# A change to a kernel

A Trainium2 kernel in raw Bass. Each change is traced through the code before it is run; then its result is given, and at the end why.

## The inputs

From the reference program:

~~~python
kernel_name = 'mk_early_fusion_d1_tok_img768_r4_eb64e7'
~~~

The reference program's inputs, by name, type and shape:

~~~text
x: float32 [32, 3, 64, 64]
txt: float32 [32, 128, 192]
L0_tok_ln_gamma: float32 [3840]
L0_tok_ln_beta: float32 [3840]
L0_tok_W: float32 [3840, 192]
L0_tok_b: float32 [192]
L0_attn_W_Q: float32 [12, 192, 64]
L0_attn_W_K: float32 [12, 192, 64]
L0_attn_W_V: float32 [12, 192, 64]
L0_attn_W_O: float32 [768, 192]
L0_ffn_Wr: float32 [192, 8]
L0_ffn_w1: float32 [8, 192, 768]
L0_ffn_b1: float32 [8, 768]
L0_ffn_w2: float32 [8, 768, 192]
L0_ffn_b2: float32 [8, 192]
~~~

## The kernel

This version passes the check below. Parts that the changes do not touch are left out, as marked.

~~~python
from contextlib import ExitStack
import concourse.bass as bass
from concourse import mybir
F32 = mybir.dt.float32
F16 = mybir.dt.float16
BF16 = mybir.dt.bfloat16
I32 = mybir.dt.int32
U32 = mybir.dt.uint32
ALU = mybir.AluOpType
ACT = mybir.ActivationFunctionType
X = mybir.AxisListType.X
P = 128
EPS = 1e-5
D = 192
NI, IT, TT = 32, 16, 128
SEQ = IT + TT
TOK = NI * SEQ
H, DH = 12, 64
HD = H * DH
NE, FF = 8, 768
CAP = int(TOK / NE * 1.5)
WC, EC, TC, ROW = D, D + 2, D + 3, D + 4
XP = 18
WS = 64.0
QS = 8.0
RS = 1024.0
NPAIR_A = 2
NPAIR = NPAIR_A + NI // 2
UNITS = 8
KB = [[(0, 0, 128)], [(128, 0, 64), (0, 64, 64)], [(64, 0, 128)]]
BLK = [P] * (CAP // P) + ([CAP % P] if CAP % P else [])
NB = len(BLK)
FB = CAP // P
HALF = CAP // 2
def head_of(pos):
    g, r = divmod(pos, 3)
    return 6 * (g // 2) + g % 2 + 2 * r
def build(nc, x, txt, gam, bet, wemb, bemb, wq, wk, wv, wo, wr, w1, b1, w2, b2, out):
    himg_d = nc.dram_tensor("himg_d", (NI * IT, D), F32, kind="Internal").ap()
    vimg_d = nc.dram_tensor("vimg_d", (NI * IT, 2, HD), F16, kind="Internal").ap()
    xg_d = nc.dram_tensor("xg_d", (NE * CAP, ROW), I32, kind="Internal").ap()
    with ExitStack() as ctx:
        def sb(name, shape, dt, c=ctx):
            return c.enter_context(nc.sbuf_tensor(name, shape, dt))
        def sem(name):
            return ctx.enter_context(nc.semaphore(name))
        def ps(name, shape, dt):
            return ctx.enter_context(nc.psum_tensor(name, shape, dt))
        ident = sb("ident", [P, P], F16)
# ... lines 50 to 52 left out
        tri = sb("tri", [P, P], F16)
        ones = sb("ones", [P, P], F16)
        rowmask = sb("rowmask", [P, 8, P], F16)
# ... lines 56 to 72 left out
        ops = ps("ops", [P, 512], F32)
        po = ps("po", [P, 512], F32)
        poh = po[:, :].bitcast(F16)
# ... lines 76 to 123 left out
        def load192(eng, dst, src, s):
            n = 0
            for b, parts in enumerate(KB):
                for r, p0, k in parts:
                    eng.dma_start(dst(b, p0, k), src(r, k)).then_inc(s, 16)
                    n += 1
            return n
        SPLITS = [(0, 0), (1, 1), (2, 0), (3, 1)]
        LDW = [16 * 6, 16 * 12, 16 * 6, 16 * (12 + 4)]
        def split_hi(a, n, what, place):
            a.wait_ge(ld_w[n], LDW[n])
            if what < 3:
                a.activation(wqkvh[:, what, 0:HD], stage[:, place, 0:HD], ACT.Copy, scale=QS)
                a.activation(wqkvh[:, what, HD:3 * HD], stage[:, place, HD:3 * HD], ACT.Copy, scale=WS).then_inc(sp_hi, 1)
            else:
                a.activation(wrh[:, :, :], wr32[:, :, :], ACT.Copy, scale=RS)
                a.activation(woh[:, :, :], stage[:, place, 0:6 * D].rearrange("p (c n) -> p c n", n=D),
                             ACT.Copy, scale=WS).then_inc(sp_hi, 1)
        def split_lo(v, n, what, place):
            v.wait_ge(ld_w[n], LDW[n])
            v.wait_ge(sp_hi, n + 1)
            if what < 2:
                v.scalar_tensor_tensor(wqkvl[:, what, 0:HD], stage[:, place, 0:HD], QS, wqkvh[:, what, 0:HD],
                                       ALU.mult, ALU.subtract)
                v.scalar_tensor_tensor(wqkvl[:, what, HD:3 * HD], stage[:, place, HD:3 * HD], WS,
                                       wqkvh[:, what, HD:3 * HD], ALU.mult, ALU.subtract).then_inc(sp_lo, 1)
            elif what == 3:
                v.scalar_tensor_tensor(wrl[:, :, :], wr32[:, 0:2, :], RS, wrh[:, 0:2, :], ALU.mult, ALU.subtract)
                v.scalar_tensor_tensor(wol[:, :, :], stage[:, place, 0:6 * D].rearrange("p (c n) -> p c n", n=D), WS,
                                       woh[:, :, :], ALU.mult, ALU.subtract).then_inc(sp_lo, 1)
        def evac_t(eng, w, odd):
            for q in range(odd, 8, 2):
                n = min(8, 60 - 8 * q)
                eng.wait_ge(e_tp, 8 * w + q + 1)
                if w and q == odd:
                    eng.wait_ge(e_ps, w)
                dst = tte[:, 8 * q:8 * q + n, :]
                src = ptp[odd][:, 0:n * P].rearrange("p (n q) -> p n q", n=n)
                if odd:
                    eng.tensor_copy(dst, src).then_inc(e_td, 1)
                else:
                    eng.activation(dst, src, ACT.Copy).then_inc(e_ta, 1)
        OFF = [(1, 1), (1, 0), (1, 2), (0, 1), (2, 1)]
        with nc.Block() as block:
# ... lines 168 to 211 left out
            def _(g):
                g.memset(ident[:, :], 0.0).then_inc(c_set, 1)
                g.memset(identb[:, :], 0.0).then_inc(c_set, 1)
                g.memset(maskt[:, :, :], 0.0).then_inc(c_set, 1)
                g.memset(maski[:, :, :], 0.0).then_inc(c_set, 1)
                g.memset(tri[:, :], 1.0).then_inc(c_set, 1)
                g.memset(ones[:, :], 1.0).then_inc(c_set, 1)
                g.memset(rowmask[:, :, :], 1.0).then_inc(c_set, 1)
                g.memset(seli[:, :], 1.0).then_inc(c_set, 1)
                g.memset(zrow[:, :, :], 0).then_inc(c_set, 1)
# ... lines 222 to 237 left out
                g.iota(iota8[:, :], pattern=[[1, NE]], base=0, channel_multiplier=0,
                       allow_small_or_imprecise_dtypes=True).then_inc(c_set, 1)
                g.iota(zid, pattern=[[P, NB], [1, 1]], base=TOK, channel_multiplier=1).then_inc(c_set, 1)
                g.wait_ge(c_set, 21)
# ... lines 242 to 262 left out
                for w in range(4):
                    g.wait_ge(e_nx, w + 1)
                    g.wait_ge(e_hi, w + 1)
                    if w >= 2:
                        g.wait_ge(e_tp, 8 * (w - 1))
                    g.tensor_tensor(nxl[:, w % 2], nx[:, :, :, :].rearrange("p s r c -> p s (r c)"), nxh[:, w % 2], ALU.subtract).then_inc(e_lo, 1)
                g.wait_ge(pref, 16 * (2 * NE + 2))
            @block.scalar
            def _(a):
                for n, (what, place) in enumerate(SPLITS[:2]):
                    split_hi(a, n, what, place)
                for h in range(2):
                    a.wait_ge(e_wg, 2 + h)
                    a.activation(weh[:, 15 * h:15 * h + 15, :], wg[:, 15 * h:15 * h + 15, :], ACT.Copy).then_inc(e_wh, 1)
                for w in range(4):
                    a.wait_ge(e_nx, w + 1)
                    if w >= 2:
                        a.wait_ge(e_tp, 8 * (w - 1))
                    a.activation(nxh[:, w % 2], nx[:, :, :, :].rearrange("p s r c -> p s (r c)"), ACT.Copy).then_inc(e_hi, 1)
                    if w >= 1:
                        evac_t(a, w - 1, 0)
# ... lines 284 to 287 left out
            def _(v):
# ... lines 289 to 308 left out
                for h in range(2):
                    v.wait_ge(e_wh, h + 1)
                    v.tensor_tensor(wel[:, 15 * h:15 * h + 15, :], wg[:, 15 * h:15 * h + 15, :],
                                    weh[:, 15 * h:15 * h + 15, :], ALU.subtract).then_inc(e_wl, 1)
                v.wait_ge(e_beta, 1)
                v.tensor_tensor(cb[:, :], po[:, 0:D], bb[:, :], ALU.add).then_inc(ec, 1)
                v.wait_ge(e_beta, 2)
                v.tensor_copy(b1t[:, :], pj[0][:, 0:NE * 6])
                v.wait_ge(e_rs, 1)
                def window(w):
                    if w:
                        v.wait_ge(e_lo, w)
                        v.wait_ge(e_hi, w)
                    rows = pad[:, :, :, 16 * w:16 * w + 16].rearrange("p c r w -> p (c r) w")
                    shifted = bass.AP(tensor=rows.tensor, offset=rows.offset, ap=[rows.ap[0], [1, 3], rows.ap[1], rows.ap[2]])
                    v.tensor_scalar(nx[:, :, :, :], shifted, emv[:, w, 0:1], ers[:, w:w + 1],
                                    ALU.subtract, ALU.mult).then_inc(e_nx, 1)
                window(0)
                window(1)
                for w in range(4):
# ... lines 329 to 334 left out
                    v.wait_ge(ec, 13)
                    v.scalar_tensor_tensor(him[:, w, :], ops[:, 0:D], 1.0 / WS, cb[:, :], ALU.mult, ALU.add).then_inc(e_him, 1)
            @block.tensor
            def _(pe):
# ... lines 339 to 383 left out
        xn = sb("xn", [P, 2, D], F32, att)
        x16 = sb("x16", [P, 2, 2, 2 * D], F16, att)
# ... lines 386 to 400 left out
        at = sb("at", [P, 2, 2, 6, P], F16, att)
# ... lines 402 to 416 left out
        ma = sb("ma", [P, 4, NE], F16, att)
        mb = sb("mb", [P, 4, NE], F16, att)
        c4 = sb("c4", [P, 4 * NE], F32, att)
# ... lines 420 to 431 left out
        mimg = sb("mimg", [P, 4, NE], F16, att)
        ipre = sb("ipre", [P, NI * NE], F32, att)
        cimg = sb("cimg", [P, 4, NE], F32, att)
# ... lines 435 to 447 left out
        S = {n: sem(n) for n in names}
        def isb(p):
            return not isinstance(p, int) or p >= NPAIR_A
        def wait(eng, name, v):
            if isinstance(v, int) and v <= 0:
                return
            eng.wait_ge(S[name], v)
            if eng is nc.sync and not isinstance(v, int):
                fixed(eng)
        def fixed(eng):
            eng.nop(nofuse=True)
        class Chain:
            def __init__(self, name):
                self.name, self.n = name, 0
            def done(self, ins):
                ins.then_inc(S[self.name], 1)
                self.n = self.n + 1
                return ins
            def here(self, eng):
                eng.wait_ge(S[self.name], self.n)
        SLOTS = 11
        LAG_T, LAG_V = 2, 3
        def unit(u):
            return u // 4, u % 4
        def step_pe(pe, s, par, pre, pro, attn, post, place):
# ... lines 473 to 493 left out
            def transpose_x(p):
                wait(pe, "x16r", p + 1)
                wait(pe, "pjl", 10 * pp + 9)
                for j in range(2):
                    for b in range(3):
                        mm = pe.transpose(pjh[0][:, (3 * j + b) * P:(3 * j + b + 1) * P],
                                          x16[:, apar, j, b * P:(b + 1) * P], ident[:, :])
                mm.then_inc(S["xtp"], 1)
            for k in range(SLOTS):
# ... lines 503 to 533 left out
                        pe.transpose(bank[:, r * P:(r + 1) * P], ph[:, u % 2, r, :], ident[:, :])
                        mm = pe.transpose(bank[:, (3 + r) * P:(4 + r) * P], pl[:, u % 2, r, :], ident[:, :])
                    if isb(pa):
                        mm = pe.transpose(bank[:, 6 * P:7 * P], pi[:, u % 2, :, :, :].rearrange("p r t c -> p (r t c)"),
                                          ident[:, :])
                    mm.then_inc(S["ptd"], 1)
                if post:
                    post_pe(pe, k, pq, 1 - apar)
                if attn and LAG_V <= k:
                    u = k - LAG_V
                    j, g = unit(u)
                    wait(pe, "ptv" if u % 2 else "pta", 4 * pa + u // 2 + 1)
                    if u % 2 == 0:
                        wait(pe, "ond", 4 * pa + u // 2)
                    if u == 0 and isb(pa):
                        wait(pe, "vil", 16 * 12 * (pa - 1))
                    z = u % 2 * 192
                    if isb(pa):
                        for w in range(2):
                            mm = pe.matmul(ops[:, z:z + 192], pt[:, u % 2, 6, :],
                                           vi[:, apar, j, w, g, :, :].rearrange("p r d -> p (r d)"), start=w == 0, stop=False)
# ... lines 555 to 561 left out
                                       stop=st or r == 2)
                    mm.then_inc(S["pvd"], 1)
        TERMS = [(0, 0, 0), (0, 1, 1), (0, 2, 2), (1, 0, 0), (1, 1, 1)]
        def post_pe(pe, k, p, par):
            if k < 4:
                j, z = divmod(k, 2)
                wait(pe, *(("cpd", p) if k == 0 else ("ate", 4 * p + k)))
                wait(pe, "asl", 4 * p + 2 * j + 2)
                for c in range(6):
                    mm = pe.transpose(poh[:, c * P:(c + 1) * P], a16[:, par, j, z, c * P:(c + 1) * P], ident[:, :])
                mm.then_inc(S["atp"], 1)
            if k == 4:
                wait(pe, "ate", 4 * p + 4)
                for j in range(2):
                    n = 0
                    for c in range(6):
                        for z, w in ((0, woh), (0, wol), (1, woh)):
                            mm = pe.matmul(po[:, j * D:(j + 1) * D], at[:, j, z, c, :], w[:, c, :], start=n == 0, stop=n == 17)
                            n += 1
                mm.then_inc(S["wod"], 1)
            if k == 7:
                wait(pe, "h1d", p + 1)
                wait(pe, "l2l", p + 1)
                for j in range(2):
                    for b in range(3):
                        mm = pe.transpose(poh[:, (3 * j + b) * P:(3 * j + b + 1) * P], x2_of(p)[:, j, b * P:(b + 1) * P], ident[:, :])
                mm.then_inc(S["x2p"], 1)
            if k == 8:
                wait(pe, "x2e", p + 1)
                for j in range(2):
                    for n, (w, b, e) in enumerate(TERMS):
                        mm = pe.matmul(po[:, j * NE:(j + 1) * NE], x2t[:, e, j * P:(j + 1) * P], (wrh, wrl)[w][:, b, :],
                                       start=n == 0, stop=n == 4)
                mm.then_inc(S["rtd"], 1)
            if k == 10:
                wait(pe, "mhd", p + 1)
                if isb(p):
                    pe.matmul(po[:, 0:32], tri[:, :], ma[:, :, :].rearrange("p a e -> p (a e)"), start=True, stop=False)
                    mm = pe.matmul(po[:, 0:32], ones[:, :], mb[:, :, :].rearrange("p a e -> p (a e)"), start=False, stop=True)
                elif p == 0:
                    mm = pe.matmul(po[:, 0:NE], ident[:, :], mimg[:, 0, :], start=True, stop=True)
                else:
                    im = mimg[:, :, :].rearrange("p t e -> p (t e)")
                    pe.matmul(po[:, 0:32], tri[:, :], im, start=True, stop=True)
                    for q in range(8):
                        mm = pe.matmul(po[:, 32 * (q + 1):32 * (q + 2)], rowmask[:, q, :], im, start=True, stop=True)
                mm.then_inc(S["cud"], 1)
        def step_dve(v, ch, s, par, pre, pro, attn, post, place):
            pp, pa, pq, pr = s, s - 1, s - 2, s - 3
            apar = 1 - par
            def norm(b):
                j, hb = divmod(b, 2)
                wait(v, "pvd", 8 * pa + 2 * b + 2)
                wait(v, "exd", 8 * pa + 2 * b + 2)
                wait(v, "asl", 4 * pa + b - 1)
                wait(v, "ond", 4 * pa + b)
                v.reciprocal(ri[:, :], rs[:, j, 2 * hb:2 * hb + 2, :].rearrange("p g r -> p (g r)")).then_inc(S["rid"], 1)
                wait(v, "rid", 4 * pa + b + 1)
                v.tensor_tensor(a32[:, b % 2, :, :], ops[:, 0:384].rearrange("p (h d) -> p h d", h=6),
                                ri[:, :].unsqueeze(2).broadcast_to((P, 6, DH)), ALU.mult).then_inc(S["ond"], 1)
            for k in range(SLOTS + 1):
                if attn and k < UNITS:
# ... lines 624 to 626 left out
                    v.tensor_reduce(nm[:, k % 2, :], sps[k % 2][:, 0:3 * SEQ].rearrange("p (r c) -> p r c", r=3)[:, :, lo:SEQ],
                                    X, ALU.max, negate=True).then_inc(S["mxd"], 1)
                if attn and 1 <= k <= UNITS:
                    u = k - 1
                    wait(v, "exd", 8 * pa + u + 1)
                    wait(v, "ptd", 8 * pa + u - 1)
                    v.tensor_copy(ph[:, u % 2, :, :], p32[:, u % 2, :, IT:SEQ]).then_inc(S["phd"], 1)
                    if isb(pa):
                        v.tensor_copy(pi[:, u % 2, 0:3, 0, :], p32[:, u % 2, :, 0:IT]).then_inc(S["phi"], 1)
                if attn and k >= 5 and k % 2 == 1:
                    norm((k - 5) // 2)
                if place and k == 0:
                    place_dve(v, ch, pr)
                if pro and k < 10:
                    n = k
                    wait(v, "pjh", 10 * pp + n + 1)
                    bank = pj[k % 2]
                    if k < 6:
                        v.scalar_tensor_tensor(qk[:, par, 1, n, :, :, IT:SEQ], bank[:, :].rearrange("p (t j c) -> p t j c", t=2, j=2),
                                               1.0 / WS, qk[:, par, 0, n, :, :, IT:SEQ], ALU.mult, ALU.subtract).then_inc(S["pjl"], 1)
                    else:
                        j, hf = divmod(k - 6, 2)
                        v.scalar_tensor_tensor(v16[:, par, j, 1, hf * 384:(hf + 1) * 384], bank[:, 0:384], 1.0 / WS,
                                               v16[:, par, j, 0, hf * 384:(hf + 1) * 384], ALU.mult, ALU.subtract).then_inc(S["pjl"], 1)
                if attn and LAG_T <= k < LAG_T + UNITS and k % 2 == 1:
                    u = k - LAG_T
# ... lines 653 to 661 left out
                    ch.here(v)
                    fixed(v)
                    for j in range(2):
                        v.bn_aggr(mv[:, j, :], bst[:, j, :]).then_inc(S["stat"], 1)
                if pre and k == 4:
                    scaled(v, hin[:, (par + 1) % 2], mv, rstd, xn, s + 1, "rst", "x16r", "xna")
                if post and k < SLOTS:
                    post_dve(v, ch, k, pq)
        def evac_pt(f, pa, u):
            n = 7 if isb(pa) else 6
            return f(pt[:, u % 2, 0:n, :], ptp[u % 2][:, 0:n * P].rearrange("p (n c) -> p n c", n=n))
        def post_dve(v, ch, k, p):
            B = isb(p)
            if k == 4:
                wait(v, "wod", p + 1)
                wait(v, "hres_ld", 16 * (p + 1))
                wait(v, "outd", 32 * p)
                wait(v, "l2n", 2 * p)
                v.scalar_tensor_tensor(h1[:, :, :], po[:, 0:2 * D].rearrange("p (j n) -> p j n", j=2), 1.0 / WS, hres[:, p_par(p), :, :],
                                       ALU.mult, ALU.add).then_inc(S["h1d"], 1)
                wait(v, "h1d", p + 1)
                for j in range(2):
                    ch.done(v.bn_stats(bst2[:, j, :], h1[:, j, :]))
                ch.here(v)
                fixed(v)
                for j in range(2):
                    v.bn_aggr(mv2[:, j, :], bst2[:, j, :]).then_inc(S["st2"], 1)
            if k == 5:
                scaled(v, h1, mv2, rstd2, xn2, p, "l2r", "l2l", "l2n")
            if k == 8:
                wait(v, "rtd", p + 1)
                wait(v, "erd", p)
                ch.done(v.tensor_scalar(lg[:, :, :], po[:, 0:2 * NE].rearrange("p (j e) -> p j e", j=2), 1.0 / RS, None, ALU.mult))
                ch.here(v)
                fixed(v)
                for j in range(2):
# ... lines 698 to 700 left out
                for j in range(2):
                    ch.done(v.max_index(mi[:, j, :], mx[:, j, :], lg[:, j, :]))
                v.tensor_tensor(dl[:, :, :], mx[:, :, :], mx[:, :, 0:1].broadcast_to((P, 2, 8)), ALU.subtract).then_inc(S["dld"], 1)
                ch.here(v)
                t0 = 2 * p if not B else None
# ... lines 706 to 712 left out
                if B:
                    wait(v, "cud", p)
                    ch.done(v.tensor_tensor(ma[:, 0:2, :], oht[:, :, 0, :], oht[:, :, 1, :], ALU.add))
                    ch.here(v)
                    ch.done(v.tensor_copy(mb[:, 1:3, :], ma[:, 0:1, :].broadcast_to((P, 2, NE))))
                    v.tensor_tensor(mb[:, 3, :], ma[:, 0, :], ma[:, 1, :], ALU.add).then_inc(S["mhd"], 1)
                    ch.here(v)
                else:
                    v.tensor_tensor(mimg[:, t0:t0 + 2, :], oht[:, :, 0, :], oht[:, :, 1, :], ALU.add).then_inc(S["mhd"], 1)
            if k == 9:
                wait(v, "erd", p + 1)
                ch.done(v.tensor_reduce(sm[:, 0:2], exr[:, :, :], X, ALU.add))
                ch.here(v)
                ch.done(v.reciprocal(sm[:, 2:4], sm[:, 0:2]))
                ch.here(v)
                ch.done(v.tensor_tensor(pk[:, :, :], exr[:, :, 0:2], sm[:, 2:4].unsqueeze(2).broadcast_to((P, 2, 2)), ALU.mult))
# ... lines 729 to 736 left out
                ch.done(v.tensor_tensor(r_[:, :, WC:WC + 2].bitcast(F32), pk[:, :, :], sm[:, 6:8].unsqueeze(2).broadcast_to((P, 2, 2)), ALU.mult))
                ch.done(v.tensor_copy(r_[:, :, EC].bitcast(F32), (ix[:, :, 0] if B else iximg[:, 2 * p:2 * p + 2, 0])))
                if B:
                    ch.done(v.tensor_copy(r_[:, :, TC], tid[:, :]))
                    ch.here(v)
                    ch.done(v.tensor_scalar(tid[:, :], tid[:, :], float(2 * SEQ), None, ALU.add))
            if k == 10:
                wait(v, "cud", p + 1)
                if B:
                    wait(v, "sld", p)
                    v.tensor_copy(c4[:, :], po[:, 0:32]).then_inc(S["cpd"], 1)
                elif p == 0:
                    v.tensor_copy(cimg[:, 0, :], po[:, 0:NE]).then_inc(S["cpd"], 1)
                else:
                    wait(v, "cpd", 1)
                    ch.done(v.tensor_copy(ipre[:, :].rearrange("p (t j e) -> p t j e", t=4, j=8),
                                          po[:, 32:288].rearrange("p (j t e) -> p t j e", j=8, t=4)))
                    ch.here(v)
                    v.tensor_copy(cimg[:, :, :], po[:, 0:32].rearrange("p (t e) -> p t e", t=4)).then_inc(S["cpd"], 1)
        def place_dve(v, ch, p):
            wait(v, "cpd", p + 1)
            if isb(p):
                b0 = 2 * (p - 2)
                cur = tb[:, bass.ds(b0 * NE, NE)].unsqueeze(1).broadcast_to((P, 2, NE))
                cc = c4[:, :].rearrange("p (a e) -> p a e", a=4)
                ch.done(v.tensor_tensor(pos[:, :, :], cc[:, 0:2, :], cur, ALU.add))
                ch.done(v.tensor_tensor(tb[:, bass.ds((b0 + 1) * NE, 2 * NE)].rearrange("p (a e) -> p a e", a=2), cc[:, 2:4, :], cur, ALU.add))
                ch.here(v)
                ch.done(v.tensor_tensor(pos[:, :, :], pos[:, :, :],
                                        ipre[:, bass.ds(b0 * NE, 2 * NE)].rearrange("p (a e) -> p a e", a=2), ALU.add))
                ch.here(v)
                slots(v, ch, ohp[:, :, :, :], oh[:, :, :, :], pos[:, :, :], pk2[:, :, :], sl[:, :, :], ov[:, :, :],
                      ix[:, :, :], sli[:, :, :], 2, "sld", p)
            elif p == 1:
                ip = ipre[:, :].rearrange("p (t j e) -> p t j e", t=4, j=8)
                for t in range(1, 4):
                    tot = ipre[:, (8 * t - 1) * NE:8 * t * NE]
                    ch.here(v)
                    ch.done(v.tensor_tensor(cimg[:, t, :], cimg[:, t, :], tot, ALU.add))
                    i = v.tensor_tensor(ip[:, t], ip[:, t], tot.unsqueeze(1).broadcast_to((P, 8, NE)), ALU.add)
                    if t < 3:
                        ch.done(i)
                    else:
                        i.then_inc(S["sld"], 2)
        def slots(v, ch, ohp_, oh_, pos_, pk_, sl_, ov_, ix_, sli_, n, name, p, also=lambda: None):
            ch.done(v.tensor_tensor(ohp_, oh_, pos_.unsqueeze(2).broadcast_to((P, n, 2, NE)), ALU.mult))
            ch.here(v)
            ch.done(v.tensor_reduce(pk_, ohp_, X, ALU.add))
            ch.here(v)
            ch.done(v.scalar_tensor_tensor(sl_, ix_, float(CAP), pk_, ALU.mult, ALU.add))
            ch.done(v.tensor_scalar(ov_, pk_, float(CAP), 65536.0, ALU.is_ge, ALU.mult))
            also()
            ch.here(v)
            if p is not None:
                wait(v, "dsp", 64 * (p - 2))
            v.tensor_tensor(sli_, sl_, ov_, ALU.add).then_inc(S[name], 1)
        def p_par(p):
            return PAR[0]
        PAR = [0]
        def step_act(a, s, par, pre, pro, attn, post, place):
            pp, pa, pq = s, s - 1, s - 2
            for k in range(SLOTS + 1):
# ... lines 799 to 809 left out
                if pre and k == 10:
                    wait(a, "xtp", s + 2)
                    a.activation(xt[:, 1 - par, :, :].rearrange("p b (j c) -> p j b c", j=2),
                                 pjh[0][:, 0:6 * P].rearrange("p (j b c) -> p j b c", j=2, b=3), ACT.Copy).then_inc(S["xte"], 1)
                if pro and k < 10:
                    n = k
# ... lines 816 to 824 left out
                    if k < 6:
                        a.activation(qk[:, par, 0, n, :, :, IT:SEQ], bank[:, :].rearrange("p (t j c) -> p t j c", t=2, j=2),
                                     ACT.Copy, scale=1.0 / WS).then_inc(S["pjh"], 1)
                    else:
                        j, hf = divmod(k - 6, 2)
                        a.activation(v16[:, par, j, 0, hf * 384:(hf + 1) * 384], bank[:, 0:384], ACT.Copy,
                                     scale=1.0 / WS).then_inc(S["pjh"], 1)
                if attn and LAG_T <= k < LAG_T + UNITS and k % 2 == 0:
                    u = k - LAG_T
                    wait(a, "ptd", 8 * pa + u + 1)
                    wait(a, "pvd", 8 * pa + u - 1)
                    evac_pt(lambda o, i: a.activation(o, i, ACT.Copy), pa, u).then_inc(S["pta"], 1)
                if attn and k >= 5 and k % 2 == 1:
                    b = (k - 5) // 2
                    j, hb = divmod(b, 2)
                    wait(a, "ond", 4 * pa + b + 1)
                    if b == 0:
                        wait(a, "atp", 4 * (pa - 1))
                    a.activation(a16[:, 1 - par, j, 0, hb * 384:(hb + 1) * 384].rearrange("p (h d) -> p h d", h=6),
                                 a32[:, b % 2, :, :], ACT.Copy).then_inc(S["ash"], 1)
                if pre and k == 5:
                    wait(a, "xna", 2 * (s + 1) + 2)
                    wait(a, "xtp", s)
                    a.activation(x16[:, 1 - par, :, 0:D], xn[:, :, :], ACT.Copy).then_inc(S["xnh"], 1)
                if post:
                    p = pq
                    if k == 5:
                        wait(a, "l2n", 2 * p + 2)
                        if isb(p):
                            wait(a, "dsp", 64 * (p - 3))
                        a.activation(x2_of(p)[:, :, 0:D], xn2[:, :, :], ACT.Copy).then_inc(S["l2h"], 1)
                    if k < 4:
                        j, z = divmod(k, 2)
                        wait(a, "atp", 4 * p + k + 1)
                        a.activation(at[:, j, z, :, :], poh[:, 0:6 * P].rearrange("p (c q) -> p c q", c=6), ACT.Copy).then_inc(S["ate"], 1)
                    if k == 7:
                        wait(a, "x2p", p + 1)
                        a.activation(x2t[:, :, :].rearrange("p b (j c) -> p j b c", j=2),
                                     poh[:, 0:6 * P].rearrange("p (j b c) -> p j b c", j=2, b=3), ACT.Copy).then_inc(S["x2e"], 1)
                    if k == 8:
                        wait(a, "dld", p + 1)
                        a.activation(exr[:, :, :], dl[:, :, :], ACT.Exp).then_inc(S["erd"], 1)
        def inv_std(g, c, rstd_, mv_, var, name, p):
            wait(g, var, 2 * p + 2)
            fixed(g)
            c.done(g.tensor_scalar(rstd_, mv_[:, :, 1], EPS, None, ALU.add))
            c.here(g)
            g.tensor_tensor(rstd_, rstd_, halfc[:, 0:2], ALU.pow).then_inc(S[name], 1)
        def scaled(v, h_, mv_, rstd_, xn_, p, inv, split, name):
            wait(v, inv, p + 1)
            wait(v, split, p)
            fixed(v)
            for j in range(2):
                v.tensor_scalar(xn_[:, j, :], h_[:, j, :], mv_[:, j, 0:1], rstd_[:, j:j + 1], ALU.subtract, ALU.mult).then_inc(S[name], 1)
        def x2_of(p):
            return (rows[:, PAR[0], :, 0:D] if isb(p) else rimg[:, 2 * p:2 * p + 2, 0:D]).bitcast(F16)
        def step_pool(g, c, s, par, pre, pro, attn, post, place):
            pp, pa, pq, pr = s, s - 1, s - 2, s - 3
            apar = 1 - par
            def split_a(b):
                j, hb = divmod(b, 2)
                wait(g, "ash", 4 * pa + b + 1)
                dst = [a16[:, apar, j, z, hb * 384:(hb + 1) * 384].rearrange("p (h d) -> p h d", h=6) for z in range(2)]
                g.tensor_tensor(dst[1], a32[:, b % 2, :, :], dst[0], ALU.subtract).then_inc(S["asl"], 1)
            for k in range(SLOTS + 1):
                if pro and isb(pp) and k == 0:
# ... lines 891 to 896 left out
                if attn and 1 <= k <= UNITS:
                    u = k - 1
                    wait(g, "phd", 8 * pa + u + 1)
                    if isb(pa):
                        wait(g, "phi", 8 * (pa - 2) + u + 1)
                        g.tensor_tensor(pi[:, u % 2, 0:3, 1, :], p32[:, u % 2, :, 0:IT], pi[:, u % 2, 0:3, 0, :], ALU.subtract).then_inc(S["pli"], 1)
                        wait(g, "pli", 8 * (pa - 2) + u + 1)
                    g.tensor_tensor(pl[:, u % 2, :, :], p32[:, u % 2, :, IT:SEQ], ph[:, u % 2, :, :], ALU.subtract).then_inc(S["pll"], 1)
                if place and isb(pr) and 1 <= k <= 4:
                    j, kk = divmod(k - 1, 2)
                    if k == 1:
                        wait(g, "sld", pr + 1)
                    fixed(g)
                    g.indirect_dma_start(xg_d, bass.IndirectOffsetOnAxis(ap=sli[:, j, kk:kk + 1], axis=0),
                                         rows[:, apar, j, :], None, bounds_check=NE * CAP - 1, oob_is_err=False).then_inc(S["dsp"], 16)
                if attn and k >= 5 and k % 2 == 1:
                    split_a((k - 5) // 2)
                if pre and k == 3:
                    inv_std(g, c, rstd[:, :], mv, "stat", "rst", s + 1)
                if pre and k == 6:
                    x_ = x16[:, (par + 1) % 2]
                    wait(g, "xnh", s + 2)
                    g.tensor_tensor(x_[:, :, D:2 * D], xn[:, :, :], x_[:, :, 0:D], ALU.subtract).then_inc(S["x16r"], 1)
                if post and k == 5:
                    inv_std(g, c, rstd2[:, :], mv2, "st2", "l2r", pq)
                if post and k == 6:
                    wait(g, "l2h", pq + 1)
                    x_ = x2_of(pq)
                    g.tensor_tensor(x_[:, :, D:2 * D], xn2[:, :, :], x_[:, :, 0:D], ALU.subtract).then_inc(S["l2l"], 1)
                if pro and not isb(pp) and k == 8:
                    wait(g, "pjl", 10 * pp + 6)
                    g.tensor_copy(kimg[:, :, :, 256 * pp:256 * (pp + 1)].rearrange("p z m (j c) -> p z m j c", j=2),
                                  qk[:, par, :, :, 1, :, IT:SEQ]).then_inc(S["kcp"], 1)
        def h_of(p):
            if isb(p):
                return txt[bass.ds(2 * (p - 2), 2)].rearrange("t p n -> p t n")
            return himg_d[256 * p:256 * (p + 1)].rearrange("(t p) n -> p t n", t=2)
        out_i = out[0:TOK, :].rearrange("(b s) n -> b s n", s=SEQ)
        def step_sp(sp, s, par, pre, pro, attn, post, place):
            pp, pa, pq = s, s - 1, s - 2
            if pre:
# ... lines 938 to 972 left out
        def stages(s):
            return dict(pre=0 <= s + 1 < NPAIR, pro=0 <= s < NPAIR, attn=0 <= s - 1 < NPAIR, post=0 <= s - 2 < NPAIR,
                        place=0 <= s - 3 < NPAIR)
# ... lines 976 to 1006 left out
        def finish_pool(g, c):
            g.wait_ge(S["init"], 2)
            for t in range(4):
                for kk in range(2):
                    g.indirect_dma_start(xg_d, bass.IndirectOffsetOnAxis(ap=slia[:, t, kk:kk + 1], axis=0), rimg[:, t, :], None,
                                         bounds_check=NE * CAP - 1, oob_is_err=False).then_inc(S["dsp"], 16)
            g.wait_ge(S["dsp"], 64 * (NPAIR - NPAIR_A + 2))
        with nc.Block() as block:
            @block.sync
            def _(sp):
                sp.wait_ge(S["init"], 1)
                run(sp, lambda s, par, st: step_sp(sp, s, par, **st))
                sp.wait_ge(S["outd"], 32 * NPAIR)
            @block.gpsimd
            def _(g):
# ... lines 1022 to 1034 left out
            def _(a):
                run(a, lambda s, par, st: step_act(a, s, par, **st))
            @block.vector
            def _(v):
                ch = Chain("chain")
                v.wait_ge(S["init"], 1)
                run(v, lambda s, par, st: step_dve(v, ch, s, par, **st), ch)
                finish_dve(v, ch)
            @block.tensor
            def _(pe):
                run(pe, lambda s, par, st: step_pe(pe, s, par, **st))
# ... lines 1046 to 1064 left out
        NX = (NB + 1) // 2
        NQ = 12
        F2AT = {0: 0, 2: 1, 4: 2, 6: 3, 8: 4, 9: 5, 11: 6}
        PREP0 = 7
        def m_sp(sp, t, par, prep, one, two):
            if prep:
# ... lines 1071 to 1076 left out
                for b, parts in enumerate(KB):
                    for r, p0, k in parts:
                        sp.dma_start(stage[p0:p0 + k, place, b * FF:(b + 1) * FF], w1[e, r:r + k, :].rearrange("o r n -> (o r) n")).then_inc(S["w1d"], 16)
                wait(sp, "xld", 32 * n)
                wait(sp, "gtp", NX * (n - 1))
                wait(sp, "sel", 2 * (n - 1))
                sp.dma_start(xg[:, place, 0:FB, :], xg_d[bass.ds(n * CAP, FB * P), :].rearrange("(b p) n -> p b n", p=P)).then_inc(S["xld"], 16)
                sp.dma_start(xg[0:CAP - FB * P, place, FB, :], xg_d[bass.ds(n * CAP + FB * P, CAP - FB * P), :]).then_inc(S["xld"], 16)
                wait(sp, "w2d", 16 * n)
                wait(sp, "w2ld", n - 1)
# ... lines 1087 to 1089 left out
                wait(sp, "y1d", NB * (n - 1))
                sp.dma_start(b2s[:, place, :], b2[e].broadcast_to((P, D))).then_inc(S["b2d"], 16)
        def m_pe(pe, t, par, prep, one, two):
            def rows_t(q):
                if q == 0:
                    wait(pe, "xld", 32 * (t + 2))
                wait(pe, "gte", NX * (t + 1) + q - 1)
                for b in range(2 * q, min(2 * q + 2, NB)):
                    for c in range(3):
                        o = xtb[q % 2][:, ((b % 2) * 3 + c) * P:((b % 2) * 3 + c) * P + BLK[b]]
                        mm = pe.transpose(o, xg[0:BLK[b], 1 - par, b, c * DH:(c + 1) * DH].bitcast(F16), ident[0:BLK[b], 0:BLK[b]])
                mm.then_inc(S["gtp"], 1)
# ... lines 1102 to 1129 left out
        def m_act(a, t, par, prep, one, two):
            def w1_hi():
                wait(a, "w1d", 16 * 4 * (t + 2))
                wait(a, "f1d", NQ * t)
                a.activation(w1h[:, 1 - par, :, :], stage[:, 1 - par, 0:3 * FF].rearrange("p (b n) -> p b n", b=3), ACT.Copy,
                             scale=WS).then_inc(S["w1hd"], 1)
            for q in range(NQ):
                if one:
# ... lines 1138 to 1145 left out
                    wait(a, "gld", NQ * t + q + 1)
                    a.activation(h16[:, par, 0, m, hf * HALF:(hf + 1) * HALF], g32[:, q % 2, :], ACT.Copy).then_inc(S["hhd"], 1)
                if one and q == 1:
                    wait(a, "w2d", 16 * (t + 1))
# ... lines 1150 to 1154 left out
                if two and q in F2AT:
# ... lines 1156 to 1158 left out
                    if u == 0:
                        wait(a, "sel", 2 * (tt + 1))
                        wait(a, "add", 16 * NB * tt)
                    a.activation(y2[0:n, u, :], y1[0:n, u % 2, :], ACT.Copy, scale=wsel[0:n, 1 - par, 2, u:u + 1]).then_inc(S["y2d"], 1)
            if prep and not one:
                w1_hi()
        def m_dve(v, ch, t, par, prep, one, two):
            def w1_lo():
                wait(v, "w1hd", t + 2)
                v.scalar_tensor_tensor(w1l[:, 1 - par, :, :], stage[:, 1 - par, 0:2 * FF].rearrange("p (b n) -> p b n", b=2), WS,
                                       w1h[:, 1 - par, 0:2, :], ALU.mult, ALU.subtract).then_inc(S["w1ld"], 1)
            def rows_e(q):
                wait(v, "gtp", NX * (t + 1) + q + 1)
                for b in range(2 * q, min(2 * q + 2, NB)):
                    i = v.tensor_copy(xgt[:, 1 - par, :, b * P:b * P + BLK[b]],
                                      xtb[q % 2][:, (b % 2) * 3 * P:((b % 2) * 3 + 3) * P].rearrange("p (c n) -> p c n", c=3)[:, :, 0:BLK[b]])
                i.then_inc(S["gte"], 1)
            def choose():
                wait(v, "xld", 32 * (t + 1))
                wait(v, "add", 16 * NB * (t - 1))
                x_ = xg[:, par]
                wt = [x_[:, :, WC + z].bitcast(F32) for z in range(2)]
                fixed(v)
                for z, op in ((0, ALU.is_equal), (1, ALU.not_equal)):
                    ch.done(v.scalar_tensor_tensor(wsel[:, par, z, :], x_[:, :, EC].bitcast(F32), iota8[:, bass.ds(t, 1)],
                                                   wt[z], op, ALU.mult))
                v.tensor_copy(tok[:, par, :, 0], x_[:, :, TC]).then_inc(S["sel"], 1)
                ch.here(v)
                v.tensor_tensor(wsel[:, par, 2, :], wsel[:, par, 0, :], wsel[:, par, 1, :], ALU.add).then_inc(S["sel"], 1)
# ... lines 1188 to 1191 left out
            for q in range(NQ):
                if one:
                    m, hf = divmod(q, 2)
                    wait(v, "hhd", NQ * t + q + 1)
                    c = slice(hf * HALF, (hf + 1) * HALF)
                    v.tensor_tensor(h16[:, par, 1, m, c], g32[:, q % 2, :], h16[:, par, 0, m, c], ALU.subtract).then_inc(S["hld"], 1)
                if one and q == 1:
                    wait(v, "w2hd", t + 1)
                    v.scalar_tensor_tensor(w2l[:, par, :, :], stage[:, par, 3 * FF:].rearrange("p (c n) -> p c n", n=D), WS,
                                           w2h[:, par, :, :], ALU.mult, ALU.subtract).then_inc(S["w2ld"], 1)
                if prep and one and q == 3:
                    w1_lo()
# ... lines 1204 to 1216 left out
        def m_pool(g, t, par, prep, one, two):
            if two:
                tt = t - 1
                for u, n in enumerate(BLK):
                    wait(g, "y2d", NB * tt + u + 1)
                    if u == 0:
                        wait(g, "sel", 2 * (tt + 1))
                        wait(g, "add", 16 * NB * tt)
                    fixed(g)
                    g.indirect_dma_start(out, bass.IndirectOffsetOnAxis(ap=tok[0:n, 1 - par, u, :], axis=0),
                                         y2[0:n, u, :], None, compute_op=ALU.add).then_inc(S["add"], 16)
# ... lines 1228 to 1243 left out
            def _(sp):
                steps(sp, lambda *a: m_sp(sp, *a))
                sp.wait_ge(S["add"], 16 * NB * NE)
            @block.gpsimd
            def _(g):
                steps(g, lambda *a: m_pool(g, *a))
            @block.scalar
            def _(a):
                steps(a, lambda *b: m_act(a, *b))
            @block.vector
            def _(v):
                v.memset(xg[:, :, FB, :], 0).then_inc(S["xgz"], 1)
                ch = Chain("mchain")
                steps(v, lambda *a: m_dve(v, ch, *a), ch)
            @block.tensor
            def _(pe):
                steps(pe, lambda *a: m_pe(pe, *a))
INS = ["x", "txt", "L0_tok_ln_gamma", "L0_tok_ln_beta", "L0_tok_W", "L0_tok_b", "L0_attn_W_Q", "L0_attn_W_K", "L0_attn_W_V",
       "L0_attn_W_O", "L0_ffn_Wr", "L0_ffn_w1", "L0_ffn_b1", "L0_ffn_w2", "L0_ffn_b2"]
def kernel(**inputs):
# ... lines 1264 to 1268 left out
    for name in INS:
        a = np.ascontiguousarray(inputs[name])
        arrays[f"in_{name}"] = a
        args.append(nc.dram_tensor(f"in_{name}", a.shape, mybir.dt.from_np(a.dtype), kind="ExternalInput").ap())
    out = nc.dram_tensor("out", (TOK + CAP, D), F32, kind="ExternalOutput").ap()
# ... lines 1274 to 1277 left out
~~~

## The check

Each version is built for the chip and then run in the instruction-level simulator with its race detector on. The run must end, and the outputs must be finite and agree with the reference within bounds. A version can fail by a data race, a semaphore race, a deadlock, NaN or inf, wrong values, a read of memory that it has not written, or a refusal by the build. The simulator fills memory that was never written with NaN and refuses most reads of bytes that still belong to an earlier tile.

## Change 1, to the kernel above

~~~diff
--- before.py
+++ after.py
@@ -537,6 +537,8 @@
                         mm = pe.transpose(bank[:, 6 * P:7 * P], pi[:, u % 2, :, :, :].rearrange("p r t c -> p (r t c)"),
                                           ident[:, :])
                     mm.then_inc(S["ptd"], 1)
+                if place and k == (1 if isb(s - 3) else 0):
+                    count_pe(pe, s - 3)
                 if post:
                     post_pe(pe, k, pq, 1 - apar)
                 if attn and LAG_V <= k:
@@ -545,6 +547,8 @@
                     wait(pe, "ptv" if u % 2 else "pta", 4 * pa + u // 2 + 1)
                     if u % 2 == 0:
                         wait(pe, "ond", 4 * pa + u // 2)
+                    if u == 0 and place:
+                        wait(pe, "cpd", s - 2)
                     if u == 0 and isb(pa):
                         wait(pe, "vil", 16 * 12 * (pa - 1))
                     z = u % 2 * 192
@@ -565,7 +569,12 @@
         def post_pe(pe, k, p, par):
             if k < 4:
                 j, z = divmod(k, 2)
-                wait(pe, *(("cpd", p) if k == 0 else ("ate", 4 * p + k)))
+                if k == 0:
+                    wait(pe, "dld", p)
+                    if isinstance(p, int) and 0 < p < 3:
+                        wait(pe, "cpd", p)
+                else:
+                    wait(pe, "ate", 4 * p + k)
                 wait(pe, "asl", 4 * p + 2 * j + 2)
                 for c in range(6):
                     mm = pe.transpose(poh[:, c * P:(c + 1) * P], a16[:, par, j, z, c * P:(c + 1) * P], ident[:, :])
@@ -579,33 +588,35 @@
                             mm = pe.matmul(po[:, j * D:(j + 1) * D], at[:, j, z, c, :], w[:, c, :], start=n == 0, stop=n == 17)
                             n += 1
                 mm.then_inc(S["wod"], 1)
-            if k == 7:
+            if k == 8:
                 wait(pe, "h1d", p + 1)
                 wait(pe, "l2l", p + 1)
                 for j in range(2):
                     for b in range(3):
                         mm = pe.transpose(poh[:, (3 * j + b) * P:(3 * j + b + 1) * P], x2_of(p)[:, j, b * P:(b + 1) * P], ident[:, :])
                 mm.then_inc(S["x2p"], 1)
-            if k == 8:
+            if k == 9:
                 wait(pe, "x2e", p + 1)
                 for j in range(2):
                     for n, (w, b, e) in enumerate(TERMS):
                         mm = pe.matmul(po[:, j * NE:(j + 1) * NE], x2t[:, e, j * P:(j + 1) * P], (wrh, wrl)[w][:, b, :],
                                        start=n == 0, stop=n == 4)
                 mm.then_inc(S["rtd"], 1)
-            if k == 10:
-                wait(pe, "mhd", p + 1)
-                if isb(p):
-                    pe.matmul(po[:, 0:32], tri[:, :], ma[:, :, :].rearrange("p a e -> p (a e)"), start=True, stop=False)
-                    mm = pe.matmul(po[:, 0:32], ones[:, :], mb[:, :, :].rearrange("p a e -> p (a e)"), start=False, stop=True)
-                elif p == 0:
-                    mm = pe.matmul(po[:, 0:NE], ident[:, :], mimg[:, 0, :], start=True, stop=True)
-                else:
-                    im = mimg[:, :, :].rearrange("p t e -> p (t e)")
-                    pe.matmul(po[:, 0:32], tri[:, :], im, start=True, stop=True)
-                    for q in range(8):
-                        mm = pe.matmul(po[:, 32 * (q + 1):32 * (q + 2)], rowmask[:, q, :], im, start=True, stop=True)
-                mm.then_inc(S["cud"], 1)
+        def count_pe(pe, p):
+            wait(pe, "mhd", p + 1)
+            if isb(p):
+                wait(pe, "ond", 4 * (p + 2))
+                cc = ops[:, 384:416]
+                pe.matmul(cc, tri[:, :], ma[:, :, :].rearrange("p a e -> p (a e)"), start=True, stop=False)
+                mm = pe.matmul(cc, ones[:, :], mb[:, :, :].rearrange("p a e -> p (a e)"), start=False, stop=True)
+            elif p == 0:
+                mm = pe.matmul(po[:, 0:NE], ident[:, :], mimg[:, 0, :], start=True, stop=True)
+            else:
+                im = mimg[:, :, :].rearrange("p t e -> p (t e)")
+                pe.matmul(po[:, 0:32], tri[:, :], im, start=True, stop=True)
+                for q in range(8):
+                    mm = pe.matmul(po[:, 32 * (q + 1):32 * (q + 2)], rowmask[:, q, :], im, start=True, stop=True)
+            mm.then_inc(S["cud"], 1)
         def step_dve(v, ch, s, par, pre, pro, attn, post, place):
             pp, pa, pq, pr = s, s - 1, s - 2, s - 3
             apar = 1 - par
@@ -635,8 +646,6 @@
                         v.tensor_copy(pi[:, u % 2, 0:3, 0, :], p32[:, u % 2, :, 0:IT]).then_inc(S["phi"], 1)
                 if attn and k >= 5 and k % 2 == 1:
                     norm((k - 5) // 2)
-                if place and k == 0:
-                    place_dve(v, ch, pr)
                 if pro and k < 10:
                     n = k
                     wait(v, "pjh", 10 * pp + n + 1)
@@ -665,6 +674,8 @@
                         v.bn_aggr(mv[:, j, :], bst[:, j, :]).then_inc(S["stat"], 1)
                 if pre and k == 4:
                     scaled(v, hin[:, (par + 1) % 2], mv, rstd, xn, s + 1, "rst", "x16r", "xna")
+                if place and k == (2 if isb(pr) else 0):
+                    place_dve(v, ch, pr)
                 if post and k < SLOTS:
                     post_dve(v, ch, k, pq)
         def evac_pt(f, pa, u):
@@ -672,7 +683,11 @@
             return f(pt[:, u % 2, 0:n, :], ptp[u % 2][:, 0:n * P].rearrange("p (n c) -> p n c", n=n))
         def post_dve(v, ch, k, p):
             B = isb(p)
-            if k == 4:
+            if k < 4:
+                j, z = divmod(k, 2)
+                wait(v, "atp", 4 * p + k + 1)
+                v.tensor_copy(at[:, j, z, :, :], poh[:, 0:6 * P].rearrange("p (c q) -> p c q", c=6)).then_inc(S["ate"], 1)
+            if k == 5:
                 wait(v, "wod", p + 1)
                 wait(v, "hres_ld", 16 * (p + 1))
                 wait(v, "outd", 32 * p)
@@ -686,9 +701,9 @@
                 fixed(v)
                 for j in range(2):
                     v.bn_aggr(mv2[:, j, :], bst2[:, j, :]).then_inc(S["st2"], 1)
-            if k == 5:
+            if k == 6:
                 scaled(v, h1, mv2, rstd2, xn2, p, "l2r", "l2l", "l2n")
-            if k == 8:
+            if k == 9:
                 wait(v, "rtd", p + 1)
                 wait(v, "erd", p)
                 ch.done(v.tensor_scalar(lg[:, :, :], po[:, 0:2 * NE].rearrange("p (j e) -> p j e", j=2), 1.0 / RS, None, ALU.mult))
@@ -719,7 +734,7 @@
                     ch.here(v)
                 else:
                     v.tensor_tensor(mimg[:, t0:t0 + 2, :], oht[:, :, 0, :], oht[:, :, 1, :], ALU.add).then_inc(S["mhd"], 1)
-            if k == 9:
+            if k == 10:
                 wait(v, "erd", p + 1)
                 ch.done(v.tensor_reduce(sm[:, 0:2], exr[:, :, :], X, ALU.add))
                 ch.here(v)
@@ -740,22 +755,11 @@
                     ch.done(v.tensor_copy(r_[:, :, TC], tid[:, :]))
                     ch.here(v)
                     ch.done(v.tensor_scalar(tid[:, :], tid[:, :], float(2 * SEQ), None, ALU.add))
-            if k == 10:
-                wait(v, "cud", p + 1)
-                if B:
-                    wait(v, "sld", p)
-                    v.tensor_copy(c4[:, :], po[:, 0:32]).then_inc(S["cpd"], 1)
-                elif p == 0:
-                    v.tensor_copy(cimg[:, 0, :], po[:, 0:NE]).then_inc(S["cpd"], 1)
-                else:
-                    wait(v, "cpd", 1)
-                    ch.done(v.tensor_copy(ipre[:, :].rearrange("p (t j e) -> p t j e", t=4, j=8),
-                                          po[:, 32:288].rearrange("p (j t e) -> p t j e", j=8, t=4)))
-                    ch.here(v)
-                    v.tensor_copy(cimg[:, :, :], po[:, 0:32].rearrange("p (t e) -> p t e", t=4)).then_inc(S["cpd"], 1)
         def place_dve(v, ch, p):
-            wait(v, "cpd", p + 1)
+            wait(v, "cud", p + 1)
             if isb(p):
+                v.tensor_copy(c4[:, :], ops[:, 384:416]).then_inc(S["cpd"], 1)
+                wait(v, "cpd", p + 1)
                 b0 = 2 * (p - 2)
                 cur = tb[:, bass.ds(b0 * NE, NE)].unsqueeze(1).broadcast_to((P, 2, NE))
                 cc = c4[:, :].rearrange("p (a e) -> p a e", a=4)
@@ -767,7 +771,15 @@
                 ch.here(v)
                 slots(v, ch, ohp[:, :, :, :], oh[:, :, :, :], pos[:, :, :], pk2[:, :, :], sl[:, :, :], ov[:, :, :],
                       ix[:, :, :], sli[:, :, :], 2, "sld", p)
-            elif p == 1:
+            elif p == 0:
+                v.tensor_copy(cimg[:, 0, :], po[:, 0:NE]).then_inc(S["cpd"], 1)
+            else:
+                wait(v, "cpd", 1)
+                ch.done(v.tensor_copy(ipre[:, :].rearrange("p (t j e) -> p t j e", t=4, j=8),
+                                      po[:, 32:288].rearrange("p (j t e) -> p t j e", j=8, t=4)))
+                ch.here(v)
+                v.tensor_copy(cimg[:, :, :], po[:, 0:32].rearrange("p (t e) -> p t e", t=4)).then_inc(S["cpd"], 1)
+                wait(v, "cpd", 2)
                 ip = ipre[:, :].rearrange("p (t j e) -> p t j e", t=4, j=8)
                 for t in range(1, 4):
                     tot = ipre[:, (8 * t - 1) * NE:8 * t * NE]
@@ -848,20 +860,16 @@
                     a.activation(x16[:, 1 - par, :, 0:D], xn[:, :, :], ACT.Copy).then_inc(S["xnh"], 1)
                 if post:
                     p = pq
-                    if k == 5:
+                    if k == 6:
                         wait(a, "l2n", 2 * p + 2)
                         if isb(p):
                             wait(a, "dsp", 64 * (p - 3))
                         a.activation(x2_of(p)[:, :, 0:D], xn2[:, :, :], ACT.Copy).then_inc(S["l2h"], 1)
-                    if k < 4:
-                        j, z = divmod(k, 2)
-                        wait(a, "atp", 4 * p + k + 1)
-                        a.activation(at[:, j, z, :, :], poh[:, 0:6 * P].rearrange("p (c q) -> p c q", c=6), ACT.Copy).then_inc(S["ate"], 1)
-                    if k == 7:
+                    if k == 8:
                         wait(a, "x2p", p + 1)
                         a.activation(x2t[:, :, :].rearrange("p b (j c) -> p j b c", j=2),
                                      poh[:, 0:6 * P].rearrange("p (j b c) -> p j b c", j=2, b=3), ACT.Copy).then_inc(S["x2e"], 1)
-                    if k == 8:
+                    if k == 9:
                         wait(a, "dld", p + 1)
                         a.activation(exr[:, :, :], dl[:, :, :], ACT.Exp).then_inc(S["erd"], 1)
         def inv_std(g, c, rstd_, mv_, var, name, p):
@@ -902,9 +910,9 @@
                         g.tensor_tensor(pi[:, u % 2, 0:3, 1, :], p32[:, u % 2, :, 0:IT], pi[:, u % 2, 0:3, 0, :], ALU.subtract).then_inc(S["pli"], 1)
                         wait(g, "pli", 8 * (pa - 2) + u + 1)
                     g.tensor_tensor(pl[:, u % 2, :, :], p32[:, u % 2, :, IT:SEQ], ph[:, u % 2, :, :], ALU.subtract).then_inc(S["pll"], 1)
-                if place and isb(pr) and 1 <= k <= 4:
-                    j, kk = divmod(k - 1, 2)
-                    if k == 1:
+                if place and isb(pr) and 3 <= k <= 6:
+                    j, kk = divmod(k - 3, 2)
+                    if k == 3:
                         wait(g, "sld", pr + 1)
                     fixed(g)
                     g.indirect_dma_start(xg_d, bass.IndirectOffsetOnAxis(ap=sli[:, j, kk:kk + 1], axis=0),
@@ -913,16 +921,16 @@
                     split_a((k - 5) // 2)
                 if pre and k == 3:
                     inv_std(g, c, rstd[:, :], mv, "stat", "rst", s + 1)
-                if pre and k == 6:
-                    x_ = x16[:, (par + 1) % 2]
-                    wait(g, "xnh", s + 2)
-                    g.tensor_tensor(x_[:, :, D:2 * D], xn[:, :, :], x_[:, :, 0:D], ALU.subtract).then_inc(S["x16r"], 1)
                 if post and k == 5:
                     inv_std(g, c, rstd2[:, :], mv2, "st2", "l2r", pq)
                 if post and k == 6:
                     wait(g, "l2h", pq + 1)
                     x_ = x2_of(pq)
                     g.tensor_tensor(x_[:, :, D:2 * D], xn2[:, :, :], x_[:, :, 0:D], ALU.subtract).then_inc(S["l2l"], 1)
+                if pre and k == 7:
+                    x_ = x16[:, (par + 1) % 2]
+                    wait(g, "xnh", s + 2)
+                    g.tensor_tensor(x_[:, :, D:2 * D], xn[:, :, :], x_[:, :, 0:D], ALU.subtract).then_inc(S["x16r"], 1)
                 if pro and not isb(pp) and k == 8:
                     wait(g, "pjl", 10 * pp + 6)
                     g.tensor_copy(kimg[:, :, :, 256 * pp:256 * (pp + 1)].rearrange("p z m (j c) -> p z m j c", j=2),
~~~

### Trace

1. Hunks in order.
   - step_pe: `count_pe(pe, s - 3)` is called at k 1 (text) or 0 (image) under `place`. The first PV unit waits `cpd` >= s-2.
   - post_pe: k 0 waits `dld` and, for p 1 and 2, `cpd`. The x2 transposes move from k 7 to 8 and the router matmuls from 8 to 9. The k 10 count becomes `count_pe`, whose text form writes `ops[:, 384:416]` after a wait on `ond`.
   - step_dve/post_dve: place_dve moves to k 2 (text) or stays at 0 (image), later in the slot body. The `at` evacuation moves from ACT to DVE. h1, scaled, router and finish move to k 5, 6, 9, 10. The count copies move into place_dve.
   - step_act: x2 high part at k 6, x2t at 8, Exp at 9; the `at` evacuation is removed.
   - step_pool: scatters at k 3 to 6; the x16 low part moves from 6 to 7.

2. Bank `po` with the image counts. For s=3, p=0, PE at k 0 waits `mhd` >= 1, then writes `po[:, 0:8]`. That `mhd` increment comes after the s=2, k 9 router copy of `po` finished (`ch.here`). Does the post of p=1 overwrite the count before it is copied? It waits `cpd` >= 1, and place_dve at k 0 does `tensor_copy(cimg...)` with that increment. At s=4 the image batch fills `po[:, 0:288]`, and the post of p=2 waits `cpd` >= 2. DVE increments that on the last `po` copy, after `ch.here` for the `ipre` copy. Closed.

3. `po` for text pairs. Post of p=3 waits `dld` >= 3 and no `cpd`. The p=2 router read of `po` finishes before `ch.here(v)` at k 9, and `dld` follows it on DVE. The text count no longer uses `po`, so no other reader stands in between. Closed.

4. `at` moved to DVE. The copy waits `atp` >= 4p+k+1, reads PSUM as F16 through `poh` and writes SBUF, which is legal for VectorE. Is `at` still being read by the previous wo matmuls? DVE waited `wod` >= p for the previous pair at its k 5, so no. PE at k+1 waits `ate` 4p+k+1 and at k 4 waits 4p+4. Closed by those waits.

5. Moved router chain in slot order. DVE k 5 gives `st2`; Pool k 5 gives `l2r`; DVE k 6 gives `l2n`; ACT k 6 gives `l2h`; Pool k 6 gives `l2l`; PE k 8 gives `x2p`; ACT k 8 gives `x2e`; PE k 9 gives `rtd`; DVE k 9 gives `dld`; ACT k 9 gives `erd`; DVE k 10 consumes it. Each producer stands no later than its consumer. The x16 low part at Pool k 7 waits `xnh` from ACT k 5. The code preceding `transpose_x` inside the slot loop is partly left out; its own wait on `x16r` >= p+1 orders the data.

6. `ma`, `mb` reused. DVE at s, k 9 waits `cud` >= p with p = s-2, so count s-3, issued by PE at k 1 of the same step, has finished reading. `c4` is overwritten at k 2 after the previous place's reads were chained by `ch.here`. Closed.

7. `ops` sharing in an attention step. `ops` is one 2 KiB bank; PV uses columns 0 to 383 and the count columns 384 to 415. The Trainium skill says a start matmul clears the written bits of the whole bank over the written quadrants, and any two engines in one bank and quadrant collide. The two count matmuls are adjacent on PE, so no other start lies between them. DVE's copy to `c4` increments `cpd`, and PV unit 0 waits `cpd` >= s-2 = p+1. The earlier norm reads are covered by `wait(pe, "ond", 4 * (p + 2))`. First trip: s=5, p=2, wait 16, equal to 4*pa with pa=4; pairs 0 to 3 have given 16. Middle trip: s=12, p=9, wait 44, pa=11, given 44.

8. Slot order around the new wait. PE at k 1 counts before its k 1 post; DVE needs `cud` only at k 2, after posts 0 and 1. PE's k 1 post needs `ate` from DVE k 0. PV at k 3 needs `cpd` from DVE k 2. Pool's scatters at k 3 need `sld` from that same k 2. No cycle in a full step.

9. Does the `ond` value hold when attention has run out? NPAIR = 2 + 16 = 18. `attn=0 <= s - 1 < NPAIR` ends at s=18. `place=0 <= s - 3 < NPAIR` lasts to s=20, where p=17. `ond` rises only in norm, called under `attn and k >= 5 and k % 2 == 1`, with k in 5, 7, 9, 11: four per pair. Its total is 4*18 = 72.
   - s=19, p=16: the wait is 4*18 = 72, met.
   - s=20, p=17: the wait is 4*19 = 76, which is above 72.

10. Could s=20 not run, or the value be bounded? The body of `run` is left out. finish_pool waits `dsp` >= 64 * (18 - 2 + 2) = 1152; its own eight scatters give 128, so 1024 must come from 16 text pairs at 64 each. Pool scatters pair s-3, so p=17 needs s=20. `stages` gives each engine the same `place`. `wait` only skips integers at or below zero and has no upper clamp. The printed `ond` consumers all use 4 per pair, matching norm's increments.

11. Consequence: PE stops at `ond` >= 76, `count_pe` for p=17 never issues, `cud` stays at 17, DVE stops in place_dve on `cud` >= 18, `sld` is missing, and Pool's scatters and `dsp` never complete. Nothing later on DVE raises `ond`, since attn is false.

12. Weighing: the exchanges on `po`, `at` and `ops` close on printed waits. The drain-step wait asks for four increments that no pair supplies, on every schedule. Forecast: the version hangs at the final place step.

Verdict before the run: it deadlocks (chance of passing: 4 in 100).

### Result

The version deadlocked.

~~~text
DeadlockException: Deadlock detected!
simulate(): machine quiescent with 17 timeline(s) still parked — deadlock:
  core 0 I-10597: parked on SemWait { wait: SyncWait { sync_type: semaphore, id: 153, ant_name: Some("ond"), wait_mode: sem_ge_imm, wait_value: Some(76), wait_reg: None }, receive_overhead_ns: 29 }
  core 0 I-10605: parked on SemWait { wait: SyncWait { sync_type: semaphore, id: 97, ant_name: Some("barrier_Pool_Activation_PE_DVE_SP_release"), wait_mode: sem_ge_imm, wait_value: Some(1), wait_reg: None }, receive_overhead_ns: 4 }
  core 0 I-10611: parked on SemWait { wait: SyncWait { sync_type: semaphore, id: 97, ant_name: Some("barrier_Pool_Activation_PE_DVE_SP_release"), wait_mode: sem_ge_imm, wait_value: Some(1), wait_reg: None }, receive_overhead_ns: 0 }
  core 0 I-2432: parked on SemWait { wait: SyncWait { sync_type: semaphore, id: 174, ant_name: Some("sld"), wait_mode: sem_ge_imm, wait_value: Some(18), wait_reg: None }, receive_overhead_ns: 8 }
  core 0 I-5928: parked on SemWait { wait: SyncWait { sync_type: semaphore, id: 172, ant_name: Some("cud"), wait_mode: sem_ge_imm, wait_value: Some(18), wait_reg: None }, receive_overhead_ns: 7 }
[cut]
~~~

## Trying a fix

Step 9 of the trace found this fault. The parked `ond` wait for 76 is `4 * (p + 2)` in `count_pe` at p=17, against 72 supplied. The parked `cud` and `sld` waits for 18 follow from it; the rest of the message is cut.

~~~diff
--- before.py
+++ after.py
@@ -606,5 +606,5 @@
             wait(pe, "mhd", p + 1)
             if isb(p):
-                wait(pe, "ond", 4 * (p + 2))
+                wait(pe, "ond", 4 * (min(p + 2, NPAIR) if isinstance(p, int) else p + 2))
                 cc = ops[:, 384:416]
                 pe.matmul(cc, tri[:, :], ma[:, :, :].rearrange("p a e -> p (a e)"), start=True, stop=False)
~~~

The cap gives 72 at p=16 and p=17 and leaves every earlier value alone, so the last attention reads of `ops` stay ordered before the count. At p=17 the `mhd` wait for 18 also follows the preceding `c4` copy on DVE. The drain steps likely pass integers, as the immediate 76 suggests. The remaining risk is a second fault in the moved slots that the deadlock hid, or in lines left out; the printed waits close, which favours a pass. Chance of passing: 86 in 100.

The patched version passed the check.

The patched version passed, which confirms that the unreachable count was the only fault the check met; it was not run on a chip. The patch cures the fault: at p=17 the wait still orders the count behind all 72 norms, and the change gives up nothing. That the drain steps pass plain integers was a guess at left-out lines, which the pass supports. The wait could also stand in `step_pe`, at the call of `count_pe`, with the same cap. It may not stand under `attn` there: at s=19 attention is over, `mhd` >= 17 comes from DVE k 9 of s=18, and the last norm read of `ops` comes only at k 11 of that step.

## Why change 1 failed

The deciding rule is from the code: a wait above the sum of its increments never ends. Before the change the text count went to `po` under `post`, and no printed wait on `ond` stood under `place`; the printed ones stood under `attn`, where the counter still rises. A chip's semaphores would stop likewise; the Trainium skill's page on debugging hangs lists unsatisfiable waits as a cause (not run).

The trace in hindsight. Steps 9 and 11 decided it and hold. Recounted, step 7's 16 and 44 and step 10's 1152 and 128 hold, leaving 1024 = 16 * 64. Step 10 rested on the left-out body of `run`, and step 5 partly on left-out lines before `transpose_x`; the message settles the first. Step 8's "No cycle in a full step" is consistent with the run reaching the last placement, and the patched version passing supports steps 2 to 8 in the simulator only.

To carry over. When a wait on a counter moves from one pipeline stage to a later one, evaluate it at the drain steps, where the stage that raises the counter has already ended, and compare it with the counter's total.
